# A change to a kernel

A Trainium2 kernel in Tile for eight cores. Each change is traced through the code before it is run; then its result is given, and at the end why.

## The inputs

From the reference program:

~~~python
kernel_name = 'mk_recurrent_d1_jaxref_r8_11203b'
_drawn_inputs = setup_float32
def setup_float32(seed: int=0):
    np.random.seed(seed)
    _w = jnp.asarray
    def _L0_attn_setup():
        import jax, jax.numpy as jnp
        import numpy as np
        B, S, E, H = (2, 256, 512, 32)
        D = E // H
        ROPE_BASE = 10000.0
        MASK_VAL = -66504.0
        def _rope(x, cos, sin):
            x1, x2 = jnp.split(x, 2, axis=-1)
            return jnp.concatenate([x1 * cos - x2 * sin, x2 * cos + x1 * sin], axis=-1)
        key = jax.random.key(0)
        k1, k2, k3, k4, k5 = jax.random.split(key, 5)
        return {'hidden_states': jax.random.normal(k1, (B, S, E), dtype=jnp.float32), 'qkv_w': jax.random.normal(k2, (E, 3 * E), dtype=jnp.float32) * 0.02, 'qkv_b': jax.random.normal(k3, (3 * E,), dtype=jnp.float32) * 0.02, 'out_w': jax.random.normal(k4, (E, E), dtype=jnp.float32) * 0.02, 'out_b': jax.random.normal(k5, (E,), dtype=jnp.float32) * 0.02}
    _L0_attn_in = _L0_attn_setup()
    def _L0_ffn_setup():
        import jax, jax.numpy as jnp
        import numpy as np
        LORA_SCALE = 16.0 / jnp.sqrt(16.0)
        TOP_K = 2
        key = jax.random.key(0)
        k1, k2, k3, k4 = jax.random.split(key, 4)
        B_, S, D, O, E, R = (4, 256, 512, 512, 4, 16)
        x = jax.random.normal(k1, (B_, S, D), dtype=jnp.float32)
        router_w = jax.random.normal(k2, (E, D), dtype=jnp.float32) * 0.02
        A = jax.random.normal(k3, (E, R, D), dtype=jnp.float32) * 0.02
        B = jax.random.normal(k4, (O,), dtype=jnp.float32)
        B = jax.random.normal(k4, (E, O, R), dtype=jnp.float32) * 0.02
        return {'x': x, 'router_w': router_w, 'A': A, 'B': B}
    _L0_ffn_in = _L0_ffn_setup()
    _d = {'L0_attn_hidden_states': _L0_attn_in['hidden_states'], 'L0_attn_qkv_w': _L0_attn_in['qkv_w'], 'L0_attn_qkv_b': _L0_attn_in['qkv_b'], 'L0_attn_out_w': _L0_attn_in['out_w'], 'L0_attn_out_b': _L0_attn_in['out_b'], 'L0_ffn_router_w': _L0_ffn_in['router_w'], 'L0_ffn_A': _L0_ffn_in['A'], 'L0_ffn_B': _L0_ffn_in['B']}
    _x0 = _d['L0_attn_hidden_states']
    _d['L0_attn_hidden_states'] = jax.random.normal(jax.random.fold_in(jax.random.key(0), 1), (4, 256, 512), dtype=_x0.dtype)
    del _x0
    return _d
def setup_float32(seed=0):
    import zlib
    import numpy as np
    out = dict(_drawn_inputs(seed))
    spreads = {}
    factors = {'L0_attn_qkv_w': 8.0,
     'L0_attn_qkv_b': 8.0,
     'L0_attn_out_w': 8.0,
     'L0_attn_out_b': 33.827,
     'L0_ffn_router_w': 8.0,
     'L0_ffn_A': 8.0,
     'L0_ffn_B': 8.0}
    for name, (base, spread) in spreads.items():
        noise = np.random.default_rng([zlib.crc32(name.encode()), seed]).standard_normal(out[name].shape)
        drawn = base * np.exp(spread * noise) if base else spread * noise
        out[name] = jnp.asarray(drawn.astype(out[name].dtype))
    for name, factor in factors.items():
        out[name] = (out[name] * factor).astype(out[name].dtype)
    return out
def setup_inputs():
    return {k: jnp.asarray(v).astype(jnp.bfloat16) for k, v in setup_float32(0).items()}
~~~

## The kernel

This version passes the check below.

~~~python
import numpy as np
import ml_dtypes
import concourse.bass as bass
import concourse.tile as tile
from concourse import mybir
from concourse.libnrt import PhysicalAddress, get_dma_mask_from_physical, logical_to_physical_core_id
from contextlib import ExitStack
BF = mybir.dt.bfloat16
F32 = mybir.dt.float32
ALU = mybir.AluOpType
ACT = mybir.ActivationFunctionType
AX = mybir.AxisListType
ET = mybir.EngineType
C_SHIFT = 42.0
EARLY = 32.0
MASK4 = -66504.0 * 4
Z_LO, Z_HI = 1e-32, 1e34
ALL_GOOD = 0x45800000
def input_shard_spec():
    return {"L0_attn_hidden_states": (("core_a", "core_b"), None, None)}
def _bf_as_f32(a):
    return np.ascontiguousarray(a, dtype=np.float32).astype(ml_dtypes.bfloat16).view(np.float32)
def _tables():
    inv = 1.0 / 10000.0 ** (np.arange(8) / 8.0)
    ang = np.arange(256)[:, None] * inv[None, :]
    cos, sin = np.cos(ang), np.sin(ang)
    full = np.concatenate([cos, cos, -sin, sin], axis=1).astype(np.float32)
    p = np.arange(128)
    cst = np.zeros((128, 66), np.float32)
    cst[:, 0:32] = full[:128]
    cst[:, 32:64] = full[128:]
    cst[:, 64] = (p // 16) % 2 == 0
    cst[:, 65] = (p // 16) % 2 == 1
    static = np.concatenate([_bf_as_f32(np.eye(128)), cst], axis=1)
    dyn = []
    k = np.arange(128)[:, None]
    q = np.arange(64)[None, :]
    for h in range(2):
        rope = full[h::2]
        mask = (k <= 2 * q + h).astype(np.float32)
        m = (1.0 - mask) * MASK4
        early = m + np.where(2 * q + h < 8, EARLY * 4, 0.0) * mask
        dyn.append(np.concatenate([_bf_as_f32(m), _bf_as_f32(early), rope], axis=1))
    return static, np.concatenate(dyn, axis=0)
def kernel(tc, ins, outs):
    nc = tc.nc
    out = outs[0]
    x = ins["L0_attn_hidden_states"]
    wv = ins["L0_attn_qkv_w"][:, :].rearrange("(c p) n -> p c n", p=128)
    static_np, dyn_np = _tables()
    static_d = nc.inline_tensor(static_np, name="tab_static")
    dyn_d = nc.inline_tensor(dyn_np, name="tab_dyn")
    with ExitStack() as es:
        sb = es.enter_context(tc.tile_pool(name="sb", bufs=1))
        ps = es.enter_context(tc.tile_pool(name="ps", bufs=2, space=bass.MemoryType.PSUM))
        pb = es.enter_context(tc.tile_pool(name="pb", bufs=4, space=bass.MemoryType.PSUM))
        def S2(name):
            return ps.tile([128, 1024], F32, tag="s", name=name)
        def B1(name, shape, dt):
            return pb.tile(shape, dt, tag="b", name=name)
        def T(shape, dt, name):
            return sb.tile(shape, dt, name=name)
        sched = es.enter_context(tc.manual_schedule(engines={ET.PE, ET.Activation, ET.DVE, ET.Pool, ET.SP}))
        xs = T([128, 2, 512], BF, "xs")
        nc.sync.dma_start(out=xs[:, 0, :], in_=x[0, 0:128, :])
        nc.sync.dma_start(out=xs[:, 1, :], in_=x[0, 128:256, :])
        stt = T([128, 130], F32, "stt")
        nc.sync.dma_start(out=stt[:], in_=static_d[:, :])
        ident = stt[:, 0:64].bitcast(BF)
        cst = stt[:, 64:130]
        wk = [T([128, 4, 256], BF, f"wk{i}") for i in range(2)]
        wq = [T([128, 4, 256], BF, f"wq{i}") for i in range(2)]
        wvv = T([128, 4, 512], BF, "wvv")
        wo = T([128, 4, 512], BF, "wo")
        def load_w(t, c0, n):
            nc.sync.dma_start(out=t[:], in_=wv[:, :, c0:c0 + n])
        load_w(wk[0], 512, 256)
        load_w(wq[0], 0, 256)
        xo = T([128, 512], BF, "xo")
        dyn = T([128, 96], F32, "dyn")
        mneg = dyn[:, 0:32].bitcast(BF)
        mnege = dyn[:, 32:64].bitcast(BF)
        ropeq = dyn[:, 64:96]
        load_w(wk[1], 768, 256)
        load_w(wq[1], 256, 256)
        ones = T([128, 128], BF, "ones")
        nc.gpsimd.memset(ones[:], 1.0)
        vaug = T([128, 2, 32, 17], BF, "vaug")
        nc.gpsimd.memset(vaug[:, :, :, 16:17], 1.0)
        bias = T([128, 1536], BF, "bias")
        nc.vector.memset(bias[:, 0:1024], 0.0)
        bias_o = T([128, 512], BF, "bias_o")
        e0 = T([128, 128], BF, "e0")
        nc.gpsimd.dma_start(out=bias[0:1, 0:1536], in_=ins["L0_attn_qkv_b"][:].unsqueeze(0))
        hG = nc.gpsimd.partition_id() % 2
        arw = T([68, 512], BF, "arw")
        nc.gpsimd.dma_start(out=arw[0:64, :], in_=ins["L0_ffn_A"][:, :, :].rearrange("e r f -> (e r) f"))
        nc.gpsimd.dma_start(out=arw[64:68, :], in_=ins["L0_ffn_router_w"][:, :])
        bb = T([128, 4, 64], BF, "bb")
        every = [T([128, 8, 256], BF, f"every{u}") for u in range(2)]
        epst = T([128, 1], F32, "epst")
        nc.vector.memset(epst[:], -C_SHIFT)
        half = T([128, 2], F32, "half")
        nc.vector.memset(half[:], 0.5)
        wz = T([128, 512], BF, "wz")
        nc.vector.memset(wz[:], 0.0)
        md = T([128, 72], F32, "md")
        nc.vector.memset(md[:, 68:72], -3e38)
        sdL = T([128, 3, 128], BF, "sdL")
        nc.vector.memset(sdL[:], 0.0)
        one1 = T([1, 128], BF, "one1")
        nc.vector.memset(one1[:], 1.0)
        ptL = T([128, 2, 4, 512], BF, "ptL")
        ptH = T([128, 2, 4, 4, 128], BF, "ptH")
        for i in range(2):
            nc.vector.memset(ptH[:, i, :, :, 0:64], 0.0)
        warm = T([128, 1], F32, "warm")
        nc.scalar.activation(out=warm[:], in_=epst[:], func=ACT.Exp)
        hP = nc.scalar.partition_id() % 2
        nc.scalar.dma_start(out=xo[:], in_=x[0, :, :].rearrange("(p h) e -> p h e", h=2)[:, bass.ds(hP, 1), :].rearrange("p h e -> p (h e)"))
        nc.scalar.dma_start(out=dyn[:], in_=dyn_d[bass.ds(hP * 128, 128), :])
        sA0 = S2("pj0")
        sB0 = S2("pj1")
        def filler(n):
            for i in range(n):
                nc.tensor.matmul(sB0[:, 512:1024], lhsT=wz[:, 0:128], rhs=wz[:], start=True, stop=True)
        filler(6)
        mv = T([128, 3, 2], F32, "mv")
        sdb = T([128, 3], BF, "sdb")
        rstd = T([128, 3], F32, "rstd")
        ve = T([128, 3], F32, "ve")
        sd = T([128, 3], F32, "sd")
        xc = T([128, 2, 512], BF, "xc")
        xcT = [T([128, 4, 128], BF, f"xcT{i}") for i in range(2)]
        xqT = T([128, 4, 128], BF, "xqT")
        tabs = T([128, 3, 32], F32, "tabs")
        stats = [T([128, 6], F32, f"st{i}") for i in range(3)]
        bvT = T([128, 4], F32, "bvT")
        rows = B1("rows", [128, 512], F32)
        def transp(srcs, name, p0=0, rows=128, cols=128):
            t = B1(name, [128, 4, 128], BF)
            for c, s in enumerate(srcs):
                nc.tensor.transpose(t[0:cols, c, 0:rows], s, ident[p0:p0 + rows, p0:p0 + rows])
            return t
        def sd_row(i):
            nc.tensor.matmul(rows[0:1, 128 * i:128 * i + 128], lhsT=sdb[:, i:i + 1], rhs=ident, start=True, stop=True)
        def sd_evac(i, n=1):
            nc.scalar.copy(out=sdL[0:1, i:i + n, :], in_=rows[0:1, 128 * i:128 * (i + n)].rearrange("o (n q) -> o n q", n=n))
        def ln_stats(i, src):
            nc.vector.bn_stats(out=stats[i][:], in_=src)
        def ln_mean(i):
            nc.vector.bn_aggr(out=mv[:, i, :], in_=stats[i][:])
        def ln_center(i, src):
            nc.vector.tensor_scalar(out=xc[:, i, :], in0=src, scalar1=mv[:, i, 0:1], scalar2=None, op0=ALU.subtract)
        def ln_var(i):
            nc.vector.tensor_scalar(out=ve[:, i:i + 1], in0=mv[:, i, 1:2], scalar1=1e-5, scalar2=None, op0=ALU.add)
        def ln_pow(i, n):
            c = slice(i, i + n)
            nc.gpsimd.tensor_tensor(out=sd[:, c], in0=ve[:, c], in1=half[:, 0:n], op=ALU.pow)
        def ln_sd(i, n):
            nc.scalar.copy(out=sdb[:, i:i + n], in_=sd[:, i:i + n])
        def ln_rstd(i, n):
            nc.vector.reciprocal(out=rstd[:, i:i + n], in_=sd[:, i:i + n])
        def tab_prep(i, tab):
            nc.vector.tensor_scalar(out=tabs[:, i, :], in0=tab, scalar1=rstd[:, i:i + 1], scalar2=None, op0=ALU.mult)
        def xc_T(i):
            t = transp([xc[:, i, c * 128:(c + 1) * 128] for c in range(4)], f"txc{i}")
            nc.scalar.copy(out=xcT[i][:], in_=t[:])
        def xq_half(i):
            nc.gpsimd.tensor_copy(out=xqT[:, :, 64 * i:64 * i + 64],
                                  in_=xcT[i][:].rearrange("p c (q h) -> p c q h", h=2)[:, :, :, bass.ds(hG, 1)].rearrange("p c q h -> p c (q h)"))
        KT = [[T([128, 2, 128], BF, f"KT{i}{kt}") for kt in range(2)] for i in range(2)]
        QT = [T([128, 2, 2, 128], BF, f"QT{i}") for i in range(2)]
        x0, x1, xq = (lambda c: xcT[0][:, c, :]), (lambda c: xcT[1][:, c, :]), (lambda c: xqT[:, c, :])
        def proj_mm(o, xT, wt):
            for c in range(4):
                nc.tensor.matmul(o, lhsT=xT(c), rhs=wt[:, c, :], start=(c == 0), stop=False)
        def proj_bias(o, ti, bcol):
            nc.tensor.matmul(o, lhsT=sdL[:, ti, :], rhs=bias[:, bcol:bcol + 256], start=False, stop=True)
        def proj(o, xT, wt, ti, bcol):
            proj_mm(o, xT, wt)
            proj_bias(o, ti, bcol)
        def rope(o, ti, name, add=nc.gpsimd, between=None):
            tab = tabs[:, ti, :]
            t1 = T([128, 256], F32, f"t1{name}")
            t2 = T([128, 16, 16], F32, f"t2{name}")
            ro = T([128, 256], BF, f"ro{name}")
            pv = o.rearrange("p (h d) -> p h d", d=16)
            nc.vector.tensor_tensor(out=t1[:].rearrange("p (h d) -> p h d", d=16), in0=pv,
                                    in1=tab[:, 0:16].unsqueeze(1).to_broadcast([128, 16, 16]), op=ALU.mult)
            if between is not None:
                between()
            for s in range(2):
                nc.vector.tensor_tensor(out=t2[:, :, 8 * s:8 * s + 8], in0=pv[:, :, 8 - 8 * s:16 - 8 * s],
                                        in1=tab[:, 16 + 8 * s:24 + 8 * s].unsqueeze(1).to_broadcast([128, 16, 8]), op=ALU.mult)
            add.tensor_tensor(out=ro[:], in0=t1[:], in1=t2[:].rearrange("p h d -> p (h d)"), op=ALU.add)
            return ro
        def tr2(ro, name):
            t = B1(name, [128, 2, 128], BF)
            for g in range(2):
                nc.tensor.transpose(t[:, g, :], ro[:, g * 128:g * 128 + 128], ident)
            return t
        def q_evac(i, s, t, on_act):
            if on_act:
                nc.scalar.activation(out=QT[i][:, s, :, :], in_=t[:], func=ACT.Copy, scale=cst[:, 64 + s:65 + s])
            else:
                nc.vector.tensor_scalar(out=QT[i][:, s, :, :], in0=t[:], scalar1=cst[:, 64 + s:65 + s], scalar2=None, op0=ALU.mult)
        arT = T([128, 4, 68], BF, "arT")
        xoT = T([128, 4, 128], BF, "xoT")
        bT = T([64, 512], BF, "bT")
        bb2 = T([128, 4, 4, 16], BF, "bb2")
        for i in range(2):
            ln_stats(i, xs[:, i, :])
            ln_mean(i)
            ln_center(i, xs[:, i, :])
            ln_var(i)
            if i == 0:
                ln_pow(0, 1)
                nc.gpsimd.dma_start(out=bb[:], in_=ins["L0_ffn_B"][:, :, :].rearrange("e (p c) r -> p e (c r)", p=128))
                nc.gpsimd.memset(wvv[0:1, 0, 0:1], 0.0)
                load_w(wvv, 1024, 512)
                nc.sync.dma_start(out=wo[:], in_=ins["L0_attn_out_w"][:, :].rearrange("(c p) n -> p c n", p=128))
                for e_ in every:
                    nc.sync.dma_start(out=e_[:].rearrange("p r f -> p (r f)").rearrange("p (a f) -> p a f", a=4),
                                      in_=wz[:].unsqueeze(1).to_broadcast([128, 4, 512]))
        ln_rstd(0, 1)
        ln_stats(2, xo[:])
        tab_prep(0, cst[:, 0:32])
        xc_T(0)
        ln_sd(0, 1)
        ln_mean(2)
        ln_var(2)
        xq_half(0)
        ln_pow(1, 2)
        filler(2)
        sd_row(0)
        sd_evac(0)
        xc_T(1)
        xq_half(1)
        nc.gpsimd.memset(bias_o[:], 0.0)
        nc.gpsimd.memset(e0[:], 0.0)
        nc.gpsimd.memset(e0[0:1, :], 1.0)
        k00 = sA0[:, 0:256]
        proj_mm(k00, x0, wk[0])
        proj_bias(k00, 0, 512)
        def own_scale():
            tab_prep(2, ropeq)
        rok00 = rope(k00, 0, "k00")
        ln_sd(1, 2)
        ln_rstd(1, 2)
        k10 = B1("k10", [128, 512], F32)[:, 0:256]
        proj(k10, x0, wk[1], 0, 768)
        rok10 = rope(k10, 0, "k10", between=own_scale)
        for c in range(4):
            nc.tensor.matmul(rows[:, 384 + c:385 + c], lhsT=bias[0:1, 1024 + 128 * c:1152 + 128 * c], rhs=one1[0:1, 0:1], start=True, stop=True)
        sd_row(2)
        sd_evac(2)
        q0 = sB0[:, 0:256]
        proj(q0, xq, wq[0], 2, 0)
        sd_row(1)
        sd_evac(1)
        nc.scalar.copy(out=bvT[:], in_=rows[:, 384:388])
        roq0 = rope(q0, 2, "q0", add=nc.vector)
        tab_prep(1, cst[:, 32:64])
        nc.gpsimd.dma_start(out=bias_o[0:1, :], in_=ins["L0_attn_out_b"][:].unsqueeze(0))
        nc.gpsimd.tensor_single_scalar(bb2[:], bb[:].rearrange("p e (c r) -> p c e r", c=4), 2.0, op=ALU.mult)
        m01 = T([128, 64], BF, "m01")
        nc.gpsimd.tensor_single_scalar(m01[:], mneg, -1.0, op=ALU.is_ge)
        txo = transp([xo[:, c * 128:(c + 1) * 128] for c in range(4)], "txo")
        nc.scalar.copy(out=xoT[:], in_=txo[:])
        tar = transp([arw[:, c * 128:(c + 1) * 128] for c in range(4)], "tar", rows=68)
        nc.scalar.copy(out=arT[:], in_=tar[:, :, 0:68])
        k01 = B1("k01", [128, 512], F32)[:, 0:256]
        proj(k01, x1, wk[0], 1, 512)
        def mask_pe(o, m):
            nc.tensor.matmul(o, lhsT=ident, rhs=m.unsqueeze(1).to_broadcast([128, 4, 64]),
                             start=True, stop=False, skip_group_check=True)
        def qk(o, i, j, gi, kt, q0, start=False):
            nc.tensor.matmul(o, lhsT=KT[i][kt][32 * j:32 * j + 32, gi, :], rhs=QT[i][32 * j:32 * j + 32, :, gi, q0:128],
                             start=start, stop=True, skip_group_check=True)
        def lo_mask(i, jp):
            t = S2(f"sL{i}{jp}")
            for ji in range(2):
                mask_pe(t[:, ji * 512:ji * 512 + 512].rearrange("p (n q) -> p n q", q=128)[:, :, 0:64], mnege)
            return t
        def lo_qk(t, i, jp):
            for gi in range(2):
                for ji in range(2):
                    b0 = ji * 512 + gi * 256
                    qk(t[:, b0:b0 + 256], i, jp * 2 + ji, gi, 0, 0)
            nc.scalar.activation(out=ptL[:, i, 2 * jp:2 * jp + 2, :], in_=t[:].rearrange("p (j x) -> p j x", j=2),
                                 func=ACT.Exp, bias=epst[:], scale=0.25)
        def hi(i, jp, on_pe=True):
            t = S2(f"sH{i}{jp}")
            if on_pe:
                for ji in range(2):
                    mask_pe(t[:, ji * 512:ji * 512 + 256].rearrange("p (n q) -> p n q", q=64), mneg)
            for gi in range(2):
                for ji in range(2):
                    b0 = ji * 512 + gi * 128
                    qk(t[:, b0:b0 + 128], i, jp * 2 + ji, gi, 1, 64, start=(gi == 0 and not on_pe))
            v = ptH[:, i, 2 * jp:2 * jp + 2, :, 64:128]
            nc.scalar.activation(out=v, in_=t[:].rearrange("p (j g q) -> p j g q", j=2, q=64)[:, :, 0:4, :],
                                 func=ACT.Exp, bias=epst[:], scale=0.25)
            return v
        def mask_after(v):
            v = v.rearrange("p j g q -> p (j g) q")
            nc.gpsimd.tensor_tensor(out=v, in0=v, in1=m01[:].unsqueeze(1).to_broadcast([128, 8, 64]), op=ALU.mult)
        def tr_into(t, ro):
            for g in range(2):
                nc.tensor.transpose(t[:, g, :], ro[:, g * 128:g * 128 + 128], ident)
        def q_both(i, t):
            q_evac(i, 0, t, False)
            q_evac(i, 1, t, False)
        tk00 = tr2(rok00, "tk00")
        nc.scalar.copy(out=KT[0][0][:], in_=tk00[:])
        sL00 = lo_mask(0, 0)
        tq0 = tr2(roq0, "tq0")
        q_both(0, tq0)
        rok01 = rope(k01, 1, "k01")
        tk10 = B1("tk10", [128, 2, 128], BF)
        tk01 = B1("tk01", [128, 2, 128], BF)
        q1 = B1("q1", [128, 512], F32)[:, 0:256]
        proj(q1, xq, wq[1], 2, 256)
        lo_qk(sL00, 0, 0)
        sL01 = lo_mask(0, 1)
        lo_qk(sL01, 0, 1)
        roq1 = rope(q1, 2, "q1", add=nc.vector)
        k11 = B1("k11", [128, 512], F32)[:, 0:256]
        proj_mm(k11, x1, wk[1])
        tr_into(tk01, rok01)
        proj_bias(k11, 1, 768)
        nc.vector.tensor_copy(out=KT[0][1][:], in_=tk01[:])
        tr_into(tk10, rok10)
        nc.vector.tensor_copy(out=KT[1][0][:], in_=tk10[:])
        tq1 = tr2(roq1, "tq1")
        q_both(1, tq1)
        rok11 = rope(k11, 1, "k11")
        vh0 = hi(0, 0, False)
        f = B1("ffn", [128, 512], F32)
        top = T([128, 8], F32, "top")
        dlt = T([128, 4], F32, "dlt")
        sel = T([128, 4], F32, "sel")
        eg = T([128, 4], F32, "eg")
        gs = T([128, 1], F32, "gs")
        gm = T([128, 64], BF, "gm")
        sL10 = lo_mask(1, 0)
        lo_qk(sL10, 1, 0)
        vh1 = hi(0, 1, False)
        for c in range(4):
            nc.tensor.matmul(f[:, 0:68], lhsT=xoT[:, c, :], rhs=arT[:, c, :], start=(c == 0), stop=(c == 3))
        for c in range(4):
            nc.tensor.matmul(f[:, 128:196], lhsT=ones[:], rhs=arT[:, c, :], start=(c == 0), stop=(c == 3))
        nc.vector.tensor_scalar(out=md[:, 0:68], in0=f[:, 128:196], scalar1=mv[:, 2, 0:1], scalar2=None, op0=ALU.mult)
        nc.vector.tensor_tensor(out=md[:, 0:68], in0=f[:, 0:68], in1=md[:, 0:68], op=ALU.subtract)
        nc.vector.max(out=top[:], in_=md[:, 64:72])
        nc.vector.tensor_scalar(out=dlt[:], in0=md[:, 64:68], scalar1=top[:, 0:1], scalar2=rstd[:, 2:3], op0=ALU.subtract, op1=ALU.mult)
        nc.vector.tensor_scalar(out=sel[:], in0=md[:, 64:68], scalar1=top[:, 1:2], scalar2=None, op0=ALU.is_ge)
        tbb = transp([bb2[:, c, :, :].rearrange("p e r -> p (e r)") for c in range(4)], "tbb", cols=64)
        nc.vector.tensor_copy(out=bT[:].rearrange("k (p c) -> k c p", c=4), in_=tbb[0:64, :, :])
        tk11 = B1("tk11", [128, 2, 128], BF)
        def v_mm(t, i, cs):
            for c in cs:
                nc.tensor.matmul(t[:], lhsT=(x0 if i == 0 else x1)(c), rhs=wvv[:, c, :], start=(c == 0), stop=(c == 3))
        def v_evac(t, i):
            nc.vector.tensor_scalar(out=vaug[:, i, :, 0:16], in0=t[:].rearrange("p (h d) -> p h d", d=16),
                                    scalar1=rstd[:, i:i + 1], scalar2=None, op0=ALU.mult)
        vp0 = B1("vp0", [128, 512], F32)
        v_mm(vp0, 0, (0,))
        sL11 = lo_mask(1, 1)
        lo_qk(sL11, 1, 1)
        nc.scalar.activation(out=eg[:], in_=dlt[:], func=ACT.Exp)
        tr_into(tk11, rok11)
        nc.vector.tensor_copy(out=KT[1][1][:], in_=tk11[:])
        v_mm(vp0, 0, (1, 2, 3))
        mask_after(vh0)
        mask_after(vh1)
        v_evac(vp0, 0)
        nc.vector.scalar_tensor_tensor(out=eg[:], in0=eg[:], scalar=1.0, in1=sel[:], op0=ALU.mult, op1=ALU.mult, accum_out=gs[:])
        nc.vector.reciprocal(out=gs[:], in_=gs[:])
        nc.vector.tensor_scalar(out=eg[:], in0=eg[:], scalar1=gs[:], scalar2=rstd[:, 2:3], op0=ALU.mult, op1=ALU.mult)
        nc.vector.tensor_tensor(out=gm[:].rearrange("p (e r) -> p e r", e=4), in0=md[:, 0:64].rearrange("p (e r) -> p e r", e=4),
                                in1=eg[:].unsqueeze(2).to_broadcast([128, 4, 16]), op=ALU.mult)
        mask_after(hi(1, 0, False))
        hi(1, 1)
        vp1 = B1("vp1", [128, 512], F32)
        v_mm(vp1, 1, range(4))
        nc.scalar.activation(out=vaug[:, 1, :, 0:16], in_=vp1[:].rearrange("p (h d) -> p h d", d=16), func=ACT.Copy, scale=rstd[:, 1:2])
        cc = es.enter_context(tc.collective(replica_groups=[list(range(8))], shared_outs=[e[:] for e in every], sems=2))
        ctx = T([128, 32, 16], BF, "ctx")
        ctxT = T([128, 4, 128], BF, "ctxT")
        good = T([128, 32], BF, "good")
        flag = T([1, 2], F32, "flag")
        fjunk = T([1, 32], F32, "fjunk")
        def pv_lo(o, i, js, first=True):
            for j in js:
                for gs_ in range(4):
                    hh = (gs_ // 2) * 8 + j * 2 + gs_ % 2
                    nc.tensor.matmul(o[:, hh, :], lhsT=ptL[:, i, j, gs_ * 128:gs_ * 128 + 128], rhs=vaug[:, 0, i * 16 + hh, :],
                                     start=(first and j == js[0] and gs_ == 0), stop=False, skip_group_check=True)
        def pv_hi(o, i, js):
            for j in js:
                for gs_ in range(4):
                    hh = (gs_ // 2) * 8 + j * 2 + gs_ % 2
                    nc.tensor.matmul(o[:, hh, :], lhsT=ptH[:, i, j, gs_, :], rhs=vaug[:, 1, i * 16 + hh, :],
                                     start=False, stop=True, skip_group_check=True)
        rz = T([128, 2, 16], F32, "rz")
        def norm(o, i):
            nc.vector.reciprocal(out=rz[:, i, :], in_=o[:, :, 16])
            r = rz[:].rearrange("p i h -> p (i h)")
            if i == 1:
                nc.vector.tensor_scalar(out=good[:], in0=r, scalar1=1.0 / Z_HI, scalar2=None, op0=ALU.is_ge)
            nc.vector.tensor_tensor(out=ctx[:, i * 16:i * 16 + 16, :], in0=o[:, :, 0:16],
                                    in1=rz[:, i, :].unsqueeze(2).to_broadcast([128, 16, 16]), op=ALU.mult)
            if i == 1:
                nc.vector.scalar_tensor_tensor(out=good[:], in0=r, scalar=1.0 / Z_LO, in1=good[:], op0=ALU.is_le, op1=ALU.mult)
        def ctx_evac(c, t, on_act=False):
            if on_act:
                nc.scalar.activation(out=ctxT[:, c, :], in_=t, func=ACT.Identity, bias=bvT[:, c:c + 1])
            else:
                nc.vector.tensor_scalar(out=ctxT[:, c, :], in0=t, scalar1=bvT[:, c:c + 1], scalar2=None, op0=ALU.add)
        def ctx_T(i, engines):
            cf = ctx[:].rearrange("p h d -> p (h d)")
            if i:
                ts = [B1(f"tctx{2 + c}", [128, 128], BF)[:] for c in range(2)]
            else:
                t = B1("tctx01", [128, 2, 128], BF)
                ts = [t[:, c, :] for c in range(2)]
            for c in range(2):
                nc.tensor.transpose(ts[c], cf[:, (2 * i + c) * 128:(2 * i + c + 1) * 128], ident)
            for c in range(2):
                ctx_evac(2 * i + c, ts[c], engines[c])
        o0 = B1("pv0", [128, 16, 17], F32)
        pv_lo(o0, 0, range(4))
        o1 = B1("pv1", [128, 16, 17], F32)
        pv_lo(o1, 1, range(4))
        tg = B1("tg", [128, 512], BF)
        nc.tensor.transpose(tg[0:64, 0:128], gm[:], ident)
        gmT = T([64, 128], BF, "gmT")
        nc.vector.tensor_copy(out=gmT[:], in_=tg[0:64, 0:128])
        pv_hi(o0, 0, range(4))
        norm(o0, 0)
        dl = S2("delta")[:, 0:512]
        nc.tensor.matmul(dl, lhsT=gmT[:], rhs=bT[:], start=True, stop=True)
        th = T([128, 512], F32, "th")
        nc.scalar.activation(out=th[:], in_=dl, func=ACT.Tanh)
        pv_hi(o1, 1, (2, 3, 0, 1))
        so = S2("sout")[:, 0:512]
        def out_proj(chs, first):
            if first:
                nc.tensor.matmul(so, lhsT=e0[:], rhs=bias_o[:], start=True, stop=False)
            for ch in chs:
                nc.tensor.matmul(so, lhsT=ctxT[:, ch, :], rhs=wo[:, ch, :], start=False, stop=(ch == 3))
        out_proj((), True)
        ctx_T(0, (True, True))
        norm(o1, 1)
        ctx_T(1, (False, True))
        gate = T([128, 512], F32, "gate")
        nc.vector.scalar_tensor_tensor(out=gate[:], in0=th[:], scalar=1.0, in1=dl, op0=ALU.add, op1=ALU.mult)
        out_proj((0,), False)
        fl = B1("flagp", [128, 512], F32)
        nc.tensor.matmul(fl[0:1, 0:32], lhsT=ones[:, 0:1], rhs=good[:], start=True, stop=True)
        nc.scalar.activation(out=fjunk[:], in_=fl[0:1, 0:32], func=ACT.Copy, accum_out=flag[0:1, 0:1])
        out_proj((1, 2, 3), False)
        fval = nc.values_load(flag[0:1, 0:1].bitcast(mybir.dt.int32), engines=(ET.PE, ET.Activation, ET.DVE))
        with tc.If(fval != ALL_GOOD, preferred_fallthrough_block=False):
            fm = T([128, 2, 128], BF, "fm")
            nc.vector.memset(fm[:], MASK4)
            nc.vector.memset(fm[:, 0, 64:128], 0.0)
            nc.vector.tensor_copy(out=fm[:, 0, 0:64], in_=mnege)
            nc.vector.tensor_copy(out=fm[:, 1, 64:128], in_=mneg)
            fs = S2("fs")
            ft = B1("ft", [128, 2, 128], BF)
            fo = B1("fo", [128, 17], F32)
            nm = T([128, 1], F32, "fnm")
            fp = T([128, 256], BF, "fp")
            fpT = T([128, 2, 128], BF, "fpT")
            for hd in range(32):
                i, gi, j, sp = hd // 16, (hd // 8) % 2, (hd % 8) // 2, hd % 2
                for kt in range(2):
                    nc.tensor.matmul(fs[:, kt * 128:kt * 128 + 128], lhsT=fm[:, kt, :], rhs=ident, start=(kt == 0), stop=False,
                                     skip_group_check=True)
                for kt in range(2):
                    nc.tensor.matmul(fs[:, kt * 128:kt * 128 + 128], lhsT=QT[i][32 * j:32 * j + 32, sp, gi, :],
                                     rhs=KT[i][kt][32 * j:32 * j + 32, gi, :], start=False, stop=True, skip_group_check=True)
                nc.vector.tensor_reduce(out=nm[:], in_=fs[:, 0:256], axis=AX.X, op=ALU.max)
                nc.vector.tensor_scalar(out=nm[:], in0=nm[:], scalar1=-0.25, scalar2=None, op0=ALU.mult)
                nc.scalar.activation(out=fp[:], in_=fs[:, 0:256], func=ACT.Exp, bias=nm[:], scale=0.25)
                for kt in range(2):
                    nc.tensor.transpose(ft[:, kt, :], fp[:, kt * 128:kt * 128 + 128], ident)
                nc.vector.tensor_copy(out=fpT[:], in_=ft[:])
                for kt in range(2):
                    nc.tensor.matmul(fo[:], lhsT=fpT[:, kt, :], rhs=vaug[:, kt, hd, :], start=(kt == 0), stop=(kt == 1))
                nc.vector.reciprocal(out=nm[:], in_=fo[:, 16:17])
                nc.vector.tensor_scalar(out=ctx[:, hd, :], in0=fo[:, 0:16], scalar1=nm[:], scalar2=None, op0=ALU.mult)
            for c in range(4):
                nc.tensor.transpose(ft[:, c % 2, :], ctx[:].rearrange("p h d -> p (h d)")[:, c * 128:(c + 1) * 128], ident)
                ctx_evac(c, ft[:, c % 2, :])
            out_proj(range(4), True)
        ys = []
        for u in range(2):
            c = slice(u * 256, u * 256 + 256)
            sg = T([128, 256], BF, f"sg{u}")
            y = T([128, 256], BF, f"y{u}")
            nc.vector.tensor_tensor(out=sg[:], in0=so[:, c], in1=gate[:, c], op=ALU.mult)
            nc.vector.tensor_tensor(out=y[:], in0=sg[:], in1=xo[:, c], op=ALU.add)
            ys.append(y)
        ob = out.rearrange("b (p h) e -> p b h e", h=2)
        nc.sync.dma_start(out=ob[:, 0, 0, 0:256], in_=ys[0][:])
        nc.scalar.dma_start(out=ob[:, 0, 0, 256:512], in_=ys[1][:])
        for arm in tc.SwitchCoreId([ET.Pool], n=128):
            rank = arm.logical % 8
            phys = [logical_to_physical_core_id(arm.logical - rank + r) for r in range(8)]
            masks = [get_dma_mask_from_physical(p, phys[0]) for p in phys]
            if rank == 0:
                cc.wait_entry_barrier(synchronizes=[e[:] for e in every])
                total = sum(bin(m).count("1") for m in masks[1:])
                for u in range(2):
                    cc.wait_inc(cc.sems[u], total, acquire=[every[u][:]])
            else:
                pa = PhysicalAddress.from_phys(phys[0])
                for u in range(2):
                    cc.remote_dma(every[u][:, rank, :], ys[u][:], remote_sem=cc.sems[u], pid=pa.pnc,
                                  routing_id=pa.rid, dma_engine_mask=masks[rank])
        for u in range(2):
            ev = every[u][:].rearrange("p (b h) f -> p b h f", h=2)
            c = slice(u * 256, u * 256 + 256)
            nc.sync.dma_start(out=ob[:, :, 1, c], in_=ev[:, :, 1, :])
            nc.scalar.dma_start(out=ob[:, 1:4, 0, c], in_=ev[:, 1:4, 0, :])
~~~

## The check

Each version is built for the chip and then run in the instruction-level simulator with its race detector on. The run must end, and the outputs must be finite and agree with the reference within bounds. A version can fail by a data race, a semaphore race, a deadlock, NaN or inf, wrong values, a read of memory that it has not written, or a refusal by the build. The simulator fills memory that was never written with NaN and refuses most reads of bytes that still belong to an earlier tile. Tile gives a tile its slot at its first write; tiles of one tag take their slots in the order in which the code first writes them, while other ready work may be reordered; a deadlock over slots is found when the kernel is built.

## Change 1, to the kernel above

~~~diff
--- before.py
+++ after.py
@@ -207,7 +207,8 @@
                 nc.vector.tensor_scalar(out=QT[i][:, s, :, :], in0=t[:], scalar1=cst[:, 64 + s:65 + s], scalar2=None, op0=ALU.mult)
         arT = T([128, 4, 68], BF, "arT")
         xoT = T([128, 4, 128], BF, "xoT")
-        bT = T([64, 512], BF, "bT")
+        bT = T([128, 512], BF, "bT")
+        gm = T([128, 128], BF, "gm")
         bb2 = T([128, 4, 4, 16], BF, "bb2")
         for i in range(2):
             ln_stats(i, xs[:, i, :])
@@ -231,12 +232,13 @@
         ln_mean(2)
         ln_var(2)
         xq_half(0)
-        ln_pow(1, 2)
+        ln_pow(2, 1)
         filler(2)
         sd_row(0)
         sd_evac(0)
         xc_T(1)
         xq_half(1)
+        ln_pow(1, 1)
         nc.gpsimd.memset(bias_o[:], 0.0)
         nc.gpsimd.memset(e0[:], 0.0)
         nc.gpsimd.memset(e0[0:1, :], 1.0)
@@ -246,8 +248,8 @@
         def own_scale():
             tab_prep(2, ropeq)
         rok00 = rope(k00, 0, "k00")
-        ln_sd(1, 2)
-        ln_rstd(1, 2)
+        ln_sd(2, 1)
+        ln_rstd(2, 1)
         k10 = B1("k10", [128, 512], F32)[:, 0:256]
         proj(k10, x0, wk[1], 0, 768)
         rok10 = rope(k10, 0, "k10", between=own_scale)
@@ -257,14 +259,18 @@
         sd_evac(2)
         q0 = sB0[:, 0:256]
         proj(q0, xq, wq[0], 2, 0)
+        ln_sd(1, 1)
         sd_row(1)
         sd_evac(1)
         nc.scalar.copy(out=bvT[:], in_=rows[:, 384:388])
         roq0 = rope(q0, 2, "q0", add=nc.vector)
+        ln_rstd(1, 1)
         tab_prep(1, cst[:, 32:64])
         nc.gpsimd.dma_start(out=bias_o[0:1, :], in_=ins["L0_attn_out_b"][:].unsqueeze(0))
         nc.gpsimd.tensor_single_scalar(bb2[:], bb[:].rearrange("p e (c r) -> p c e r", c=4), 2.0, op=ALU.mult)
         m01 = T([128, 64], BF, "m01")
+        nc.gpsimd.memset(gm[:, 64:128], 0.0)
+        nc.gpsimd.memset(bT[64:128, :], 0.0)
         nc.gpsimd.tensor_single_scalar(m01[:], mneg, -1.0, op=ALU.is_ge)
         txo = transp([xo[:, c * 128:(c + 1) * 128] for c in range(4)], "txo")
         nc.scalar.copy(out=xoT[:], in_=txo[:])
@@ -314,8 +320,8 @@
             q_evac(i, 1, t, False)
         tk00 = tr2(rok00, "tk00")
         nc.scalar.copy(out=KT[0][0][:], in_=tk00[:])
+        tq0 = tr2(roq0, "tq0")
         sL00 = lo_mask(0, 0)
-        tq0 = tr2(roq0, "tq0")
         q_both(0, tq0)
         rok01 = rope(k01, 1, "k01")
         tk10 = B1("tk10", [128, 2, 128], BF)
@@ -343,7 +349,6 @@
         sel = T([128, 4], F32, "sel")
         eg = T([128, 4], F32, "eg")
         gs = T([128, 1], F32, "gs")
-        gm = T([128, 64], BF, "gm")
         sL10 = lo_mask(1, 0)
         lo_qk(sL10, 1, 0)
         vh1 = hi(0, 1, False)
@@ -357,7 +362,7 @@
         nc.vector.tensor_scalar(out=dlt[:], in0=md[:, 64:68], scalar1=top[:, 0:1], scalar2=rstd[:, 2:3], op0=ALU.subtract, op1=ALU.mult)
         nc.vector.tensor_scalar(out=sel[:], in0=md[:, 64:68], scalar1=top[:, 1:2], scalar2=None, op0=ALU.is_ge)
         tbb = transp([bb2[:, c, :, :].rearrange("p e r -> p (e r)") for c in range(4)], "tbb", cols=64)
-        nc.vector.tensor_copy(out=bT[:].rearrange("k (p c) -> k c p", c=4), in_=tbb[0:64, :, :])
+        nc.vector.tensor_copy(out=bT[0:64, :].rearrange("k (p c) -> k c p", c=4), in_=tbb[0:64, :, :])
         tk11 = B1("tk11", [128, 2, 128], BF)
         def v_mm(t, i, cs):
             for c in cs:
@@ -379,12 +384,17 @@
         nc.vector.scalar_tensor_tensor(out=eg[:], in0=eg[:], scalar=1.0, in1=sel[:], op0=ALU.mult, op1=ALU.mult, accum_out=gs[:])
         nc.vector.reciprocal(out=gs[:], in_=gs[:])
         nc.vector.tensor_scalar(out=eg[:], in0=eg[:], scalar1=gs[:], scalar2=rstd[:, 2:3], op0=ALU.mult, op1=ALU.mult)
-        nc.vector.tensor_tensor(out=gm[:].rearrange("p (e r) -> p e r", e=4), in0=md[:, 0:64].rearrange("p (e r) -> p e r", e=4),
+        nc.vector.tensor_tensor(out=gm[:, 0:64].rearrange("p (e r) -> p e r", e=4), in0=md[:, 0:64].rearrange("p (e r) -> p e r", e=4),
                                 in1=eg[:].unsqueeze(2).to_broadcast([128, 4, 16]), op=ALU.mult)
         mask_after(hi(1, 0, False))
         hi(1, 1)
         vp1 = B1("vp1", [128, 512], F32)
-        v_mm(vp1, 1, range(4))
+        v_mm(vp1, 1, (0, 1, 2))
+        tg = B1("tg", [128, 512], BF)
+        nc.tensor.transpose(tg[:, 0:128], gm[:], ident)
+        gmT = T([128, 128], BF, "gmT")
+        nc.vector.tensor_copy(out=gmT[:], in_=tg[:, 0:128])
+        v_mm(vp1, 1, (3,))
         nc.scalar.activation(out=vaug[:, 1, :, 0:16], in_=vp1[:].rearrange("p (h d) -> p h d", d=16), func=ACT.Copy, scale=rstd[:, 1:2])
         cc = es.enter_context(tc.collective(replica_groups=[list(range(8))], shared_outs=[e[:] for e in every], sems=2))
         ctx = T([128, 32, 16], BF, "ctx")
@@ -432,18 +442,14 @@
                 ctx_evac(2 * i + c, ts[c], engines[c])
         o0 = B1("pv0", [128, 16, 17], F32)
         pv_lo(o0, 0, range(4))
-        o1 = B1("pv1", [128, 16, 17], F32)
-        pv_lo(o1, 1, range(4))
-        tg = B1("tg", [128, 512], BF)
-        nc.tensor.transpose(tg[0:64, 0:128], gm[:], ident)
-        gmT = T([64, 128], BF, "gmT")
-        nc.vector.tensor_copy(out=gmT[:], in_=tg[0:64, 0:128])
-        pv_hi(o0, 0, range(4))
-        norm(o0, 0)
         dl = S2("delta")[:, 0:512]
         nc.tensor.matmul(dl, lhsT=gmT[:], rhs=bT[:], start=True, stop=True)
         th = T([128, 512], F32, "th")
         nc.scalar.activation(out=th[:], in_=dl, func=ACT.Tanh)
+        o1 = B1("pv1", [128, 16, 17], F32)
+        pv_lo(o1, 1, range(4))
+        pv_hi(o0, 0, range(4))
+        norm(o0, 0)
         pv_hi(o1, 1, (2, 3, 0, 1))
         so = S2("sout")[:, 0:512]
         def out_proj(chs, first):
@@ -456,10 +462,13 @@
         norm(o1, 1)
         ctx_T(1, (False, True))
         gate = T([128, 512], F32, "gate")
-        nc.vector.scalar_tensor_tensor(out=gate[:], in0=th[:], scalar=1.0, in1=dl, op0=ALU.add, op1=ALU.mult)
+        def gate_half(u):
+            c = slice(u * 256, u * 256 + 256)
+            nc.vector.scalar_tensor_tensor(out=gate[:, c], in0=th[:, c], scalar=1.0, in1=dl[:, c], op0=ALU.add, op1=ALU.mult)
+        gate_half(0)
         out_proj((0,), False)
         fl = B1("flagp", [128, 512], F32)
-        nc.tensor.matmul(fl[0:1, 0:32], lhsT=ones[:, 0:1], rhs=good[:], start=True, stop=True)
+        nc.tensor.matmul(fl[:, 0:32], lhsT=ones[:], rhs=good[:], start=True, stop=True)
         nc.scalar.activation(out=fjunk[:], in_=fl[0:1, 0:32], func=ACT.Copy, accum_out=flag[0:1, 0:1])
         out_proj((1, 2, 3), False)
         fval = nc.values_load(flag[0:1, 0:1].bitcast(mybir.dt.int32), engines=(ET.PE, ET.Activation, ET.DVE))
@@ -500,6 +509,8 @@
         ys = []
         for u in range(2):
             c = slice(u * 256, u * 256 + 256)
+            if u == 1:
+                gate_half(1)
             sg = T([128, 256], BF, f"sg{u}")
             y = T([128, 256], BF, f"y{u}")
             nc.vector.tensor_tensor(out=sg[:], in0=so[:, c], in1=gate[:, c], op=ALU.mult)
~~~

### Trace

1. Hunks in order.
 - `bT` becomes [128, 512]; `gm` becomes [128, 128] and is allocated earlier.
 - `ln_pow(1, 2)` is split into `ln_pow(2, 1)` and a later `ln_pow(1, 1)`.
 - `ln_sd(1, 2)` and `ln_rstd(1, 2)` are split the same way. Column 2 keeps the old place and column 1 moves later.
 - Pool memsets are added on `gm[:, 64:128]` and `bT[64:128, :]`.
 - `tq0` (tag "b") moves ahead of `sL00` (tag "s").
 - The old `gm` line goes; the `bT` and `gm` writers are narrowed to 0:64.
 - `tg`, now a 128-row transpose, and `gmT` [128, 128] move between the third and fourth matmuls of `vp1`.
 - `delta` and `th` move ahead of `pv1`.
 - `gate` is cut into `gate_half(0)`, in the old place, and `gate_half(1)`, after the `tc.If`.
 - The flag matmul gets 128 output rows.

2. The statistics split. `ve[:, 2:3]` comes from `ln_var(2)`, just before `ln_pow(2, 1)`. `ve[:, 1:2]` comes from `ln_var(1)` in the first loop, before `ln_pow(1, 1)`. Readers of column 2: `sd_row(2)` reads `sdb[:, 2:3]`, written by `ln_sd(2, 1)`. `own_scale` runs inside `rope(k10, ...)`, after `ln_rstd(2, 1)`. Readers of column 1: `sd_row(1)` follows `ln_sd(1, 1)`, and `tab_prep(1, ...)` follows `ln_rstd(1, 1)`. The slices have width 1, and `half[:, 0:1]` matches. Every column has its writer before its reader.

3. Zero padding. `gm[:, 64:128]` is written by Pool and `gm[:, 0:64]` by the DVE product with `eg`; together they cover all 128 columns that `nc.tensor.transpose(tg[:, 0:128], gm[:], ident)` reads. `bT[64:128, :]` is zeroed by Pool and `bT[0:64, :]` comes from `tbb`. In `delta` the contraction is now 128 rows, of which rows 64 to 127 are zero times zero. The values are unchanged, both memsets target SBUF, which Pool may write, and growth is under 1 KiB per partition.

4. Does `tg` inside the `vp1` group clear its accumulation? The Trainium skill's PSUM page says a transpose of 2-byte elements clears a bank's written-bits as a starting matmul does, and that a clear covers one 2 KiB bank. `vp1` is [128, 512] F32, 2048 bytes, a whole bank, and `tg` is another tile live at the same time, so it sits in another bank. The last matmul (3,) therefore adds onto intact bits.

5. Tag "b" has four slots. The order of first writes is ffn, tbb, tk11, vp0, vp1, tg, pv0, pv1. vp1 takes the slot of ffn, whose last readers are the two DVE operations on `f`, traced earlier. tg takes the slot of tbb, freed by the copy into `bT`. pv0 takes that of tk11, freed by the copy into `KT[1][1]`, and pv1 that of vp0, freed by `v_evac(vp0, 0)`. Each release depends on work written earlier, with no cycle here. The DVE instruction producing `gm` precedes `tg`, and `gmT` precedes `delta`.

6. Moving `tq0` ahead of `sL00` changes only PE order between two tags. `tq0` needs `roq0`, all of whose DVE work is written earlier. `sL00` needs the slot of `pj0`, last read by `rope(k00, ...)`. Neither waits on the other.

7. The flag: `lhsT=ones[:]` is [128, 128] and the output `fl[:, 0:32]` has 128 rows. Row 0 is still the column sum of `good`. 32 sums of 128 give 4096.0, whose bits are 0x45800000, equal to `ALL_GOOD`.

8. Tag "s", `bufs=2`, each tile [128, 1024] F32, 4096 bytes or two banks. First writes in order: pj0, pj1, sL00, sL01, sH00, sL10, sH01, sL11, sH10, sH11, delta, sout, and, inside the `tc.If`, `fs = S2("fs")`. delta takes the slot of sH10, released after its `Exp`; its earlier place still follows `hi(1, 0, False)`. sout takes that of sH11, released after `hi(1, 1)`'s `Exp`. From then on delta and sout hold both slots.

9. When is each of the two released? sout is written in the `If` by `out_proj(range(4), True)` and read afterwards by `in0=so[:, c]` in the `ys` loop, so it outlives the branch. Before the change delta's last access was the single `gate` instruction, written ahead of the `If`, and `fs` could take that slot.

10. Now `dl` has a third accessor. `gate_half(1)` runs at `if u == 1:` in the `ys` loop, after the `tc.If` body, and reads `in1=dl[:, c]` with columns 256:512. Only `gate_half(0)` precedes the branch. A release depends on all accessors of the tile, so delta is not released until that read.

11. Could `fs` get its slot otherwise? Its first write is `nc.tensor.matmul(fs[:, kt * 128:...], lhsT=fm[:, kt, :], ...)` for hd = 0. Both slots are held: one by sout, needed after the `If`, and one by delta, needed by `gate_half(1)` after the `If`.

12. Could `gate_half(1)` be scheduled earlier? `manual_schedule` names PE, Activation, DVE, Pool and SP, so DVE is in written order. An `If` is also a discrete unit that outside instructions cannot enter. `gate_half(1)` is behind the branch, whose DVE instructions (`tensor_reduce` on `fs`) need `fs`. So `fs` waits for delta's release, which waits for `gate_half(1)`, which waits for the block containing `fs`: a cycle.

13. Does it matter that the branch would likely not be taken at run time? The instructions in the branch are still scheduled and their slots assigned when the kernel is built, so the cycle exists regardless of `fval`. A deadlock over slots is found at the build.

14. The remaining place: `sg1` and `y1` follow `gate_half(1)`, so `gate[:, 256:512]` would be written before its read. `th` is in SBUF with `bufs=1` and a name of its own, so keeping it alive past the branch costs no slot.

15. Weighing: the padding, the split statistics, the moved transpose and the flag all close. The slot cycle on tag "s" between `fs`, `delta` and `sout` is certain on the printed order and is met at the build, before any value is computed. The forecast is a deadlock over PSUM slots.

Verdict before the run: it deadlocks (chance of passing: 4 in 100).

### Result

The version deadlocked.

~~~text
concourse.bass_interp.DeadlockException: Deadlock detected!
Tile fs_599 (needed by I-593, BassTileConditionalBlock from kernel.py::475) is waiting for a slot of tag 's' of pool 'ps' (bufs=2); all of that tag's slots are held by delta_507, sout_562.
If the tiles on a line above must be live at the same time, raise bufs= for their tag or give some of them another tag.
Core 0, ins I-1068, InstTensorTensor from kernel.py::516 deadlocked waiting for instruction I-1065, InstMatmult from kernel.py::459 to complete in instruction I-1068
Core 0, ins I-1068, InstTensorTensor from kernel.py::516 deadlocked waiting for instruction I-593, BassTileConditionalBlock from kernel.py::475 to start in instruction I-1068
Core 0, ins I-1069, InstTensorTensor from kernel.py::517 deadlocked waiting for instruction I-1068, InstTensorTensor from kernel.py::516 to complete in instruction I-1069
Core 0, ins I-1070, InstTensorScalarPtr from kernel.py::467 deadlocked waiting for instruction I-1069, InstTensorTensor from kernel.py::517 to start in instruction I-1070
Core 0, ins I-1073, InstTensorTensor from kernel.py::516 deadlocked waiting for instruction I-1070, InstTensorScalarPtr from kernel.py::467 to complete in instruction I-1073
Core 0, ins I-1073, InstTensorTensor from kernel.py::516 deadlocked waiting for instruction I-1065, InstMatmult from kernel.py::459 to complete in instruction I-1073
Core 0, ins I-1073, InstTensorTensor from kernel.py::516 deadlocked waiting for instruction I-1068, InstTensorTensor from kernel.py::516 to start in instruction I-1073
Core 0, ins I-1074, InstTensorTensor from kernel.py::517 deadlocked waiting for instruction I-1073, InstTensorTensor from kernel.py::516 to complete in instruction I-1074
Core 0, ins I-1075, InstDMACopy from kernel.py::520 deadlocked waiting for instruction I-1069, InstTensorTensor from kernel.py::517 to complete in instruction I-1075
Core 0, ins I-1076, InstDMACopy from concourse/kernels/
~~~

## Trying a fix

Steps 9 to 12 found this fault. The message names fs_599, needed by conditional block I-593, waiting for tag 's' of pool 'ps' (bufs=2), held by delta_507 and sout_562. I-1070, the InstTensorScalarPtr at line 467, is step 10's late `gate_half(1)`, queued behind I-1069 on DVE. A repair must put delta's last read before the branch.

~~~diff
--- before.py
+++ after.py
@@ -472,4 +472,5 @@
         nc.scalar.activation(out=fjunk[:], in_=fl[0:1, 0:32], func=ACT.Copy, accum_out=flag[0:1, 0:1])
         out_proj((1, 2, 3), False)
+        gate_half(1)
         fval = nc.values_load(flag[0:1, 0:1].bitcast(mybir.dt.int32), engines=(ET.PE, ET.Activation, ET.DVE))
         with tc.If(fval != ALL_GOOD, preferred_fallthrough_block=False):
@@ -510,6 +511,4 @@
         for u in range(2):
             c = slice(u * 256, u * 256 + 256)
-            if u == 1:
-                gate_half(1)
             sg = T([128, 256], BF, f"sg{u}")
             y = T([128, 256], BF, f"y{u}")
~~~

Both readers of `dl` now precede the `tc.If`, so delta's slot is released to `fs` without waiting on anything behind the branch, while `sout` keeps the other slot. `gate_half(1)` needs only `th` and `dl`, both written earlier, and `gate` is in SBUF. No tile is added. The risk left is a second fault that the deadlock hid, in the padding, the split statistics or the early `tg`; the printed lines show none, so a pass is likely. Chance of passing: 85 in 100.

The patched version passed the check.

The run confirms that the patched version builds and passes the simulator's check; it was not run on a chip. The patch cures the fault. It gives up the late `gate_half(1)`, which now precedes `sg0` and `y0` in DVE order; directly after `gate_half(0)` would serve too. The forecast's "Both readers of `dl`" is false: `Tanh`, `gate_half(0)` and `gate_half(1)` are three. Its "A repair must put delta's last read before the branch" is too strict. The message also offers more `bufs=` or another tag. The two pools already fill the eight PSUM banks (two tiles of two banks and four of one), so more `bufs=` has no room here. But `fs` uses only 256 of its 1024 columns, which fit in one bank, so another tag for it is a possible repair.

## Why change 1 failed

The rule, from the message and the Tile semantics: a slot returns only after every accessor of its tile, and an `If` is scheduled as one unit, so a tile first written inside it needs a slot that nothing behind it still holds.

The same `fs` line stands in the original kernel. There the single `gate` instruction over all 512 columns was written ahead of the `If`, so `delta` was free.

On a chip. The build stops while the instructions are being ordered, so no program exists and nothing reaches a chip.

The trace in hindsight. The forecast was right. Steps 9, 11 and 12 decided it, with step 10's point that `delta` is read again behind the branch, and the run of the patched version bears this out: with the last read of `delta` ahead of the branch, the deadlock is gone.

Step 5 is false in "ffn, tbb, tk11, vp0, vp1, tg, pv0, pv1": `v_mm(vp0, 0, (0,))` is written before `tr_into(tk11, rok11)`, so the first writes run ffn, tbb, vp0, tk11. The code does not show which of pv0 and pv1 gets the slot of vp0 and which that of tk11; both slots are freed by DVE work written earlier.

Step 8 is false in "pj0, pj1": `filler(6)` writes `sB0`, which is pj1, before `proj_mm(k00, x0, wk[0])` writes pj0. Step 10 is false in "a third accessor": `dl` is written by the matmul and read by the `Tanh`, `gate_half(0)` and `gate_half(1)`, so `gate_half(1)` is its fourth accessor and third reader. None of these errors touches the cycle.

The patched version keeps the hunks of steps 2, 4 and 7 and passes, which settles the doubts of steps 2 and 4 for the simulator, though no run tested one of them alone. The pass does not settle step 7: a wrong flag would only take the branch, which computes `ctx` and `so` again. No second fault was named.

To carry over. When a change moves or splits the last reader of a pooled tile past a `tc.If`, count the tiles of its tag that are live across the branch, add those of the tag that are first written inside it, and compare the sum with `bufs`, even if the branch is rarely taken.
